# Rework of the projection phase and per-tile sums in a raw-engine two-relation GNN kernel: on-chip gate columns, early first tile, split neighbour and attention sums, new PSUM bank roles

A Trainium2 kernel in raw Bass, reviewed for correctness before it was run.

## The reference

~~~python
import numpy as np
import jax
import jax.numpy as jnp
def _softmax(x, axis=-1):
    return jax.nn.softmax(x, axis=axis)
def _gelu(x):
    return jax.nn.gelu(x, approximate=True)
def _silu(x):
    return jax.nn.silu(x)
def _sigmoid(x):
    return jax.nn.sigmoid(x)
def _layernorm(x, axis=-1, eps=1e-05):
    m = jnp.mean(x, axis=axis, keepdims=True)
    v = jnp.var(x, axis=axis, keepdims=True)
    return (x - m) / jnp.sqrt(v + eps)
def _scatter_add(tgt, idx, src, axis=0):
    return tgt.at[idx].add(src)
def _segment_sum(src, seg, n):
    return jax.ops.segment_sum(src, seg, n)
kernel_name = 'mk_adj_resnorm_d1_adj_r2_a66e38'
def setup_inputs(seed: int=0):
    np.random.seed(seed)
    _w = jnp.asarray
    def _rec_inputs():
        import jax
        import jax.numpy as jnp
        _gk = jax.random.key(seed)
        x = -0.0005963 + 1.001 * jax.random.normal(jax.random.fold_in(_gk, 1), (2048, 256), jnp.float32)
        _w = (1.0 + jnp.arange(2048, dtype=jnp.float32)) ** (-0.5)
        _w = _w / _w.mean()
        _pij = jnp.clip(0.0078125 * _w[:, None] * _w[None, :], 0.0, 1.0)
        _a = jax.random.uniform(jax.random.fold_in(_gk, 2), (2048, 2048)) < _pij
        _af = _a.astype(jnp.float32)
        adj = _af
        return (x, adj)
    x, adj = _rec_inputs()
    def _L0_gnn_setup():
        import jax, jax.numpy as jnp
        import numpy as np
        N = 3072
        D_IN = 256
        D_OUT = 256
        DENSITY = 0.005
        key = jax.random.key(seed)
        ks = jax.random.split(key, 12)
        x = jax.random.normal(ks[0], (N, D_IN), dtype=jnp.float32)
        adj_a = (jax.random.uniform(ks[1], (N, N)) < DENSITY).astype(jnp.float32)
        adj_b = (jax.random.uniform(ks[2], (N, N)) < DENSITY).astype(jnp.float32)
        W_sa = jax.random.normal(ks[3], (D_IN, D_OUT), dtype=jnp.float32) * (1.414 / np.sqrt(D_IN + D_OUT))
        a_sa = jax.random.normal(ks[4], (1, 2 * D_OUT), dtype=jnp.float32) * (1.414 / np.sqrt(1 + 2 * D_OUT))
        stdv = 1.0 / np.sqrt(D_OUT)
        W_gcnb = jax.random.uniform(ks[5], (D_IN, D_OUT), minval=-stdv, maxval=stdv, dtype=jnp.float32)
        b_gcnb = jax.random.uniform(ks[6], (D_OUT,), minval=-stdv, maxval=stdv, dtype=jnp.float32)
        s = 1.0 / np.sqrt(2 * D_IN)
        Wa = jax.random.uniform(ks[7], (1, 2 * D_IN), minval=-s, maxval=s, dtype=jnp.float32)
        ba = jax.random.uniform(ks[8], (1,), minval=-s, maxval=s, dtype=jnp.float32)
        Wb = jax.random.uniform(ks[9], (1, 2 * D_IN), minval=-s, maxval=s, dtype=jnp.float32)
        bb = jax.random.uniform(ks[10], (1,), minval=-s, maxval=s, dtype=jnp.float32)
        return {'x': x, 'adj_a': adj_a, 'adj_b': adj_b, 'W_sa': W_sa, 'a_sa': a_sa, 'W_gcnb': W_gcnb, 'b_gcnb': b_gcnb, 'Wa': Wa, 'ba': ba, 'Wb': Wb, 'bb': bb}
    _L0_gnn_all = _L0_gnn_setup()
    _L0_gnn_in = {k: v for k, v in _L0_gnn_all.items() if k in ('W_sa', 'a_sa', 'W_gcnb', 'b_gcnb', 'Wa', 'ba', 'Wb', 'bb')}
    del _L0_gnn_all
    return {'x': x, 'adj': adj, 'L0_gnn_W_sa': _L0_gnn_in['W_sa'], 'L0_gnn_a_sa': _L0_gnn_in['a_sa'], 'L0_gnn_W_gcnb': _L0_gnn_in['W_gcnb'], 'L0_gnn_b_gcnb': _L0_gnn_in['b_gcnb'], 'L0_gnn_Wa': _L0_gnn_in['Wa'], 'L0_gnn_ba': _L0_gnn_in['ba'], 'L0_gnn_Wb': _L0_gnn_in['Wb'], 'L0_gnn_bb': _L0_gnn_in['bb']}
def reference(x, adj, L0_gnn_W_sa, L0_gnn_a_sa, L0_gnn_W_gcnb, L0_gnn_b_gcnb, L0_gnn_Wa, L0_gnn_ba, L0_gnn_Wb, L0_gnn_bb):
    import jax
    import jax.numpy as jnp
    def _L0_gnn_ref(x, adj_a, adj_b, W_sa, a_sa, W_gcnb, b_gcnb, Wa, ba, Wb, bb):
        import jax, jax.numpy as jnp
        import numpy as np
        N = 3072
        D_IN = 256
        D_OUT = 256
        DENSITY = 0.005
        type_sum_a = adj_a @ x
        type_sum_b = adj_b @ x
        attn_a = jax.nn.sigmoid(jnp.concatenate([type_sum_a, x], axis=1) @ Wa.T + ba)
        attn_b = jax.nn.sigmoid(jnp.concatenate([type_sum_b, x], axis=1) @ Wb.T + bb)
        h = x @ W_sa
        Hd = h.shape[1]
        s_left = h @ a_sa[0, :Hd]
        s_right = h @ a_sa[0, Hd:]
        scores = s_left[:, None] + s_right[None, :]
        e = jnp.where(adj_a != 0, jnp.exp(-jax.nn.leaky_relu(scores, 0.01)), 0.0)
        attn = e / (jnp.sum(e, axis=1, keepdims=True) + 1e-05)
        x_a = attn @ h
        x_b = adj_b @ (x @ W_gcnb) + b_gcnb
        return jax.nn.sigmoid(attn_a * x_a + attn_b * x_b)
    x = _layernorm(x + _L0_gnn_ref(x, adj, adj, L0_gnn_W_sa, L0_gnn_a_sa, L0_gnn_W_gcnb, L0_gnn_b_gcnb, L0_gnn_Wa, L0_gnn_ba, L0_gnn_Wb, L0_gnn_bb), axis=-1)
    return x
_drawn_inputs = setup_inputs
def setup_inputs(seed=0):
    import zlib
    import numpy as np
    out = dict(_drawn_inputs(seed))
    spreads = {}
    factors = {'L0_gnn_a_sa': 3.375, 'L0_gnn_b_gcnb': 8.0, 'L0_gnn_Wa': 3.152}
    for name, (base, spread) in spreads.items():
        noise = np.random.default_rng([zlib.crc32(name.encode()), seed]).standard_normal(out[name].shape)
        drawn = base * np.exp(spread * noise) if base else spread * noise
        out[name] = jnp.asarray(drawn.astype(out[name].dtype))
    for name, factor in factors.items():
        out[name] = (out[name] * factor).astype(out[name].dtype)
    return out
~~~

## The kernel before

This version passed the check below.

~~~python
import concourse.bass as bass
from concourse import mybir
from contextlib import ExitStack
def gated_two_relation_gnn_kernel(
    nc: bass.Bass,
    x: bass.AP,
    adj: bass.AP,
    W_sa: bass.AP,
    a_sa: bass.AP,
    W_g: bass.AP,
    b_g: bass.AP,
    Wa: bass.AP,
    ba: bass.AP,
    Wb: bass.AP,
    bb: bass.AP,
    out: bass.AP,
):
    fp32 = mybir.dt.float32
    f32r = mybir.dt.float32r
    u8 = mybir.dt.uint8
    ALU = mybir.AluOpType
    ACT = mybir.ActivationFunctionType
    AX = mybir.AxisListType
    P = 128
    N, D = x.shape
    NT = N // P
    NC = D // P
    PACK = 4
    NB = NT // PACK
    EW = D + 2
    MW = D + 2
    GW = D + 4
    SLOPE = 0.01
    EPS_DEN, EPS_LN = 1e-05, 1e-05
    x_v = x.rearrange("(b p q) d -> p b (q d)", b=NB, q=PACK)
    adj_v = adj.rearrange("(b p q) j -> b q p j", b=NB, q=PACK)
    out_v = out.rearrange("(b p q) d -> b q p d", b=NB, q=PACK)
    ctx = ExitStack()
    with ctx:
        def sb(name, shape, dt=fp32):
            return ctx.enter_context(nc.sbuf_tensor(name, shape, dt))
        def pb(name):
            return ctx.enter_context(nc.psum_tensor(name, [P, 512], fp32))
        def sem(name):
            return ctx.enter_context(nc.semaphore(name))
        xs = sb("xs", [P, NT, D])
        wsa = sb("wsa", [P, NC, EW])
        wg = sb("wg", [P, NC, GW])
        a_bc = sb("a_bc", [P, 2, D])
        bg_bc = sb("bg_bc", [P, D])
        gate_bias = sb("gate_bias", [P, 2])
        adj_in = sb("adj_in", [P, 2, N])
        ident = sb("ident", [P, P])
        ones = sb("ones", [P, P])
        eps = sb("eps", [P, 1])
        minus_half = sb("minus_half", [P, 1])
        x_slot = sb("x_slot", [P, 2, D])
        xT = sb("xT", [P, 2, NC, P])
        hD = sb("hD", [P, NT, EW])
        xw_hi = sb("xw_hi", [P, NT, MW], f32r)
        xw_lo = sb("xw_lo", [P, NT, MW], f32r)
        s_rl = sb("s_rl", [P, NT, 2])
        dc = sb("dc", [P, NT, 2])
        gate_own = sb("gate_own", [P, NT, 2])
        wprod = sb("wprod", [P, 2 * NC, D])
        sl_sq = sb("sl_sq", [P, 2, P])
        sl_bc = sb("sl_bc", [P, NT, P])
        mask8 = sb("mask8", [P, 2, N], u8)
        maskT = sb("maskT", [P, 2, NT, P], f32r)
        su = sb("su", [P, NT, P])
        sg = sb("sg", [P, NT, P])
        eT = sb("eT", [P, 2, NT, P])
        gz = sb("gz", [P, 2])
        gt = sb("gt", [P, 2])
        gate = sb("gate", [P, 2])
        den = sb("den", [P, 1])
        rden = sb("rden", [P, 1])
        coef = sb("coef", [P, 1])
        xb_bias = sb("xb_bias", [P, D])
        xb_gated = sb("xb_gated", [P, D])
        mix = sb("mix", [P, D])
        tmix = sb("tmix", [P, D])
        res = sb("res", [P, D])
        stats = sb("stats", [P, 6])
        mean_var = sb("mean_var", [P, 2])
        var_eps = sb("var_eps", [P, 1])
        rstd = sb("rstd", [P, 1])
        y = sb("y", [P, 2, D])
        pT = [pb("pT0"), pb("pT1")]
        pE = [pb("pE0"), pb("pE1")]
        pM = [pb("pM0"), pb("pM1")]
        pS = [pb("pS0"), pb("pS1")]
        x_in = [sem(f"x_in{b}") for b in range(NB)]
        w_in = sem("w_in")
        small_in = sem("small_in")
        adj_arrived = [sem("adj_arrived0"), sem("adj_arrived1")]
        zeros_set = sem("zeros_set")
        const = sem("const")
        wprod_done = sem("wprod_done")
        wcol_done = sem("wcol_done")
        x_slot_full = sem("x_slot_full")
        xT_made = sem("xT_made")
        xT_copied = sem("xT_copied")
        proj_done = sem("proj_done")
        dc_done = sem("dc_done")
        hi_done = sem("hi_done")
        sq_done = sem("sq_done")
        pE_read = sem("pE_read")
        pM_read = sem("pM_read")
        hD_col_done = sem("hD_col_done")
        slT_made = sem("slT_made")
        sl_bc_done = sem("sl_bc_done")
        encoded = sem("encoded")
        maskT_made = sem("maskT_made")
        decoded = sem("decoded")
        su_done = sem("su_done")
        sg_done = sem("sg_done")
        eT_done = sem("eT_done")
        sums_done = sem("sums_done")
        gz_done = sem("gz_done")
        gt_done = sem("gt_done")
        gate_done = sem("gate_done")
        den_done = sem("den_done")
        rden_done = sem("rden_done")
        coef_done = sem("coef_done")
        xb_bias_done = sem("xb_bias_done")
        xb_gated_done = sem("xb_gated_done")
        mix_done = sem("mix_done")
        tmix_done = sem("tmix_done")
        res_done = sem("res_done")
        stats_done = sem("stats_done")
        var_done = sem("var_done")
        var_eps_done = sem("var_eps_done")
        rstd_done = sem("rstd_done")
        y_done = sem("y_done")
        y_out = [sem("y_out0"), sem("y_out1")]
        block = ctx.enter_context(nc.Block())
        def steps(eng, first, last, body):
            pairs = (last - first) // 2
            if pairs > 1:
                with eng.Fori(0, pairs) as r:
                    for t in (first, first + 1):
                        body(r * 2 + t, t % 2, r + t // 2)
            else:
                for t in range(first, first + 2 * pairs):
                    body(t, t % 2, t // 2)
            if (last - first) % 2:
                body(last - 1, (last - 1) % 2, (last - 1) // 2)
        def from_tile(t, n):
            return not isinstance(t, int) or t >= n
        @block.sync
        def _(sp):
            for b in range(NB):
                sp.dma_start(xs[:, PACK * b:PACK * (b + 1), :].rearrange("p q d -> p (q d)"),
                             x_v[:, b, :]).then_inc(x_in[b], 16)
            def load(b, q):
                sp.dma_start(adj_in[:, q % 2, :], adj_v[b, q]).then_inc(adj_arrived[q % 2], 16)
            def store(b, q):
                sp.wait_ge(y_done, b * PACK + (q + 1))
                sp.dma_start(out_v[b, q], y[:, q % 2, :]).then_inc(y_out[q % 2], 16)
            load(0, 0)
            load(0, 1)
            for q in range(2, PACK):
                sp.wait_ge(encoded, q - 1)
                load(0, q)
            with sp.Fori(0, NB - 1) as b:
                for q in range(PACK):
                    sp.wait_ge(encoded, b * PACK + (q + PACK - 1))
                    load(b + 1, q)
                    store(b, q)
            for q in range(PACK):
                store(NB - 1, q)
            for slot in range(2):
                sp.wait_ge(y_out[slot], 16 * (NT // 2))
        @block.gpsimd
        def _(pool):
            nc.gpsimd.memset(ident[:], 0.0).then_inc(zeros_set, 1)
            pool.wait_ge(zeros_set, 1)
            nc.gpsimd.affine_select(out=ident[:], in_=ident[:], compare_op=ALU.not_equal, fill=1.0,
                                    base=0, pattern=[[-1, P]], channel_multiplier=1).then_inc(const, 1)
            nc.gpsimd.memset(ones[:], 1.0).then_inc(const, 1)
            nc.gpsimd.memset(eps[:], EPS_LN).then_inc(const, 1)
            nc.gpsimd.memset(minus_half[:], -0.5).then_inc(const, 1)
            nc.gpsimd.memset(hD[:, :, D + 1], 0.0).then_inc(const, 1)
            def fill_slot(k, slot, _):
                if from_tile(k, 2):
                    pool.wait_ge(xT_made, k - 1)
                nc.gpsimd.tensor_copy(x_slot[:, slot, :], xs[:, k, :]).then_inc(x_slot_full, 1)
            for b in range(NB):
                pool.wait_ge(x_in[b], 16)
                if b == 0:
                    fill_slot(0, 0, 0)
                    fill_slot(1, 1, 0)
                    steps(pool, 2, PACK, fill_slot)
                else:
                    steps(pool, PACK * b, PACK * (b + 1), fill_slot)
            def inverse_deviation(t, *_):
                pool.wait_ge(var_done, t + 1)
                nc.gpsimd.tensor_tensor(var_eps[:], mean_var[:, 1:2], eps[:], ALU.add).then_inc(var_eps_done, 1)
                pool.wait_ge(var_eps_done, t + 1)
                nc.gpsimd.tensor_tensor(rstd[:], var_eps[:], minus_half[:], ALU.pow).then_inc(rstd_done, 1)
            pool.wait_ge(const, 5)
            steps(pool, 0, NT, inverse_deviation)
        @block.scalar
        def _(act):
            act.dma_start(wsa[:, :, 0:D], W_sa.rearrange("(c p) n -> p c n", p=P)).then_inc(w_in, 16)
            act.dma_start(a_bc[:].rearrange("p s n -> p (s n)"), a_sa.to_broadcast([P, 2 * D])).then_inc(w_in, 16)
            act.dma_start(wg[:, :, 0:D], W_g.rearrange("(c p) n -> p c n", p=P)).then_inc(w_in, 16)
            with nc.allow_non_contiguous_dma(reason="columns of 128 weights"):
                for n, w in enumerate((Wa, Wb)):
                    for half in range(2):
                        col = D + 2 * half + n
                        act.dma_start(wg[:, :, col], w[0, half * D:(half + 1) * D].rearrange("(c p) -> p c", p=P)
                                      ).then_inc(w_in, 16)
            act.dma_start(bg_bc[:], b_g.rearrange("(o n) -> o n", o=1).to_broadcast([P, D])).then_inc(small_in, 16)
            act.dma_start(gate_bias[:, 0:1], ba.rearrange("(o n) -> o n", o=1).to_broadcast([P, 1])).then_inc(small_in, 16)
            act.dma_start(gate_bias[:, 1:2], bb.rearrange("(o n) -> o n", o=1).to_broadcast([P, 1])).then_inc(small_in, 16)
            def projected(k, slot, _):
                act.wait_ge(proj_done, k + 1)
                nc.scalar.activation(dc[:, k, :], pE[slot][:, D:D + 2], ACT.Exp, scale=-SLOPE).then_inc(dc_done, 1)
                nc.scalar.activation(xw_hi[:, k, :], pM[slot][:, 0:MW], ACT.Copy).then_inc(hi_done, 1)
            def keep_sl(k, slot, _):
                act.wait_ge(slT_made, k + 1)
                nc.scalar.activation(sl_bc[:, k, :], pS[slot][:, 0:P], ACT.Copy).then_inc(sl_bc_done, 1)
            def projected_and_keep(k, slot, half):
                projected(k, slot, half)
                keep_sl(k - 1, 1 - slot, half)
            projected(0, 0, 0)
            steps(act, 1, NT, projected_and_keep)
            keep_sl(NT - 1, 1, 0)
            def decode(t, slot):
                act.wait_ge(maskT_made, t + 1)
                if from_tile(t, 2):
                    act.wait_ge(sums_done, t - 1)
                nc.scalar.activation(
                    maskT[:, slot].rearrange("p (b q) i -> p b q i", q=PACK),
                    pT[slot][:, :].bitcast(u8).rearrange("p (b i q) -> p b q i", b=NB, q=PACK),
                    ACT.Copy, bias=-1.0).then_inc(decoded, 1)
            def exponentials(t):
                act.wait_ge(su_done, t + 1)
                if from_tile(t, 1):
                    act.wait_ge(eT_done, t)
                nc.scalar.activation(sg[:].rearrange("p k i -> p (k i)"), su[:].rearrange("p k i -> p (k i)"),
                                     ACT.Exp, scale=SLOPE - 1.0).then_inc(sg_done, 1)
            def gates(t):
                act.wait_ge(gz_done, t + 1)
                nc.scalar.activation(gt[:], gz[:], ACT.Tanh, scale=0.5).then_inc(gt_done, 1)
            def squash(t):
                act.wait_ge(mix_done, t + 1)
                nc.scalar.activation(tmix[:], mix[:], ACT.Tanh, scale=0.5).then_inc(tmix_done, 1)
            decode(0, 0)
            exponentials(0)
            decode(1, 1)
            exponentials(1)
            def beside_sums(t, slot, _):
                decode(t + 1, 1 - slot)
                gates(t - 1)
                exponentials(t + 1)
                squash(t - 1)
            steps(act, 1, NT - 1, beside_sums)
            for t in (NT - 2, NT - 1):
                gates(t)
                squash(t)
        @block.vector
        def _(dve):
            dve.wait_ge(w_in, 16 * 7)
            n = 0
            for c in range(NC):
                for side, col in ((1, D), (0, D + 1)):
                    nc.vector.tensor_tensor(wprod[:, n, :], wsa[:, c, 0:D], a_bc[:, side, :], ALU.mult).then_inc(wprod_done, 1)
                    n += 1
                    dve.wait_ge(wprod_done, n)
                    nc.vector.reduce_sum(wsa[:, c, col:col + 1], wprod[:, n - 1, :], axis=AX.X).then_inc(wcol_done, 1)
            def copy_xT(k, slot):
                dve.wait_ge(xT_made, k + 1)
                if from_tile(k, 2):
                    dve.wait_ge(proj_done, k - 1)
                nc.vector.tensor_copy(xT[:, slot].rearrange("p c i -> p (c i)"), pT[slot][:, 0:D]).then_inc(xT_copied, 1)
            def projected(k, slot):
                dve.wait_ge(dc_done, k + 1)
                if from_tile(k, 2):
                    dve.wait_ge(slT_made, k - 1)
                nc.vector.tensor_scalar(sl_sq[:, slot, :], ones[:], pE[slot][:, D + 1:D + 2], None,
                                        ALU.mult).then_inc(sq_done, 1)
                nc.vector.tensor_scalar(hD[:, k, 0:D], pE[slot][:, 0:D], dc[:, k, 0:1], None, ALU.mult)
                nc.vector.tensor_copy(s_rl[:, k, :], pE[slot][:, D:D + 2]).then_inc(pE_read, 1)
                dve.wait_ge(hi_done, k + 1)
                nc.vector.tensor_tensor(xw_lo[:, k, :], pM[slot][:, 0:MW], xw_hi[:, k, :].bitcast(fp32), ALU.subtract)
                nc.vector.tensor_tensor(gate_own[:, k, :], pM[slot][:, MW:GW], gate_bias[:], ALU.add).then_inc(pM_read, 1)
            def copy_and_projected(k, slot, _):
                copy_xT(k + 1, 1 - slot)
                projected(k, slot)
            def encode(t, slot, half):
                dve.wait_ge(adj_arrived[slot], half * 16 + 16)
                if from_tile(t, 2):
                    dve.wait_ge(maskT_made, t - 1)
                nc.vector.tensor_scalar(mask8[:, slot, :], adj_in[:, slot, :], 0.0, 1.0,
                                        ALU.not_equal, ALU.add).then_inc(encoded, 1)
            dve.wait_ge(const, 5)
            dve.wait_ge(small_in, 48)
            copy_xT(0, 0)
            copy_and_projected(0, 0, 0)
            copy_and_projected(1, 1, 0)
            steps(dve, 2, NT // 2, copy_and_projected)
            encode(0, 0, 0)
            steps(dve, NT // 2, NT - 1, copy_and_projected)
            encode(1, 1, 0)
            projected(NT - 1, 1)
            nc.vector.tensor_copy(hD[:, :, D], dc[:, :, 0]).then_inc(hD_col_done, 1)
            dve.wait_ge(pE_read, NT)
            dve.wait_ge(pM_read, NT)
            dve.wait_ge(sl_bc_done, NT)
            def add_s(t):
                if from_tile(t, 1):
                    dve.wait_ge(sg_done, t)
                nc.vector.tensor_tensor(su[:], sl_bc[:, t, :].unsqueeze(1).to_broadcast([P, NT, P]),
                                        s_rl[:, :, 0].unsqueeze(2).to_broadcast([P, NT, P]), ALU.add).then_inc(su_done, 1)
            def weigh(t, slot):
                dve.wait_ge(sg_done, t + 1)
                dve.wait_ge(decoded, t + 1)
                if from_tile(t, 2):
                    dve.wait_ge(sums_done, t - 1)
                flat = "p k i -> p (k i)"
                nc.vector.scalar_tensor_tensor(eT[:, slot].rearrange(flat), sg[:].rearrange(flat), 1.0,
                                               maskT[:, slot].bitcast(fp32).rearrange(flat),
                                               ALU.min, ALU.mult).then_inc(eT_done, 1)
            def gate_logits(t, slot):
                dve.wait_ge(sums_done, t + 1)
                nc.vector.tensor_tensor(gz[:], pM[slot][:, D:D + 2], gate_own[:, t, :], ALU.add).then_inc(gz_done, 1)
                nc.vector.tensor_scalar(den[:], pE[slot][:, D:D + 1], dc[:, t, 1:2], EPS_DEN,
                                        ALU.mult, ALU.add).then_inc(den_done, 1)
                dve.wait_ge(den_done, t + 1)
                nc.vector.reciprocal(rden[:], den[:]).then_inc(rden_done, 1)
            def mix_sums(t, slot):
                dve.wait_ge(gt_done, t + 1)
                nc.vector.tensor_scalar(gate[:], gt[:], 0.5, 0.5, ALU.mult, ALU.add).then_inc(gate_done, 1)
                dve.wait_ge(gate_done, t + 1)
                dve.wait_ge(rden_done, t + 1)
                nc.vector.tensor_scalar(coef[:], gate[:, 0:1], dc[:, t, 1:2], rden[:, 0:1],
                                        ALU.mult, ALU.mult).then_inc(coef_done, 1)
                nc.vector.tensor_scalar(xb_bias[:], bg_bc[:], gate[:, 1:2], None, ALU.mult).then_inc(xb_bias_done, 1)
                dve.wait_ge(xb_bias_done, t + 1)
                nc.vector.scalar_tensor_tensor(xb_gated[:], pM[slot][:, 0:D], gate[:, 1:2], xb_bias[:],
                                               ALU.mult, ALU.add).then_inc(xb_gated_done, 1)
                dve.wait_ge(coef_done, t + 1)
                dve.wait_ge(xb_gated_done, t + 1)
                nc.vector.scalar_tensor_tensor(mix[:], pE[slot][:, 0:D], coef[:, 0:1], xb_gated[:],
                                               ALU.mult, ALU.add).then_inc(mix_done, 1)
            def residual(t):
                dve.wait_ge(tmix_done, t + 1)
                nc.vector.scalar_tensor_tensor(res[:], tmix[:], 0.5, xs[:, t, :], ALU.mult, ALU.add).then_inc(res_done, 1)
                dve.wait_ge(res_done, t + 1)
                nc.vector.bn_stats(stats[:], res[:]).then_inc(stats_done, 1)
            def variance(t):
                nc.vector.bn_aggr(mean_var[:], stats[:]).then_inc(var_done, 1)
            def normalise(t, slot, half):
                dve.wait_ge(rstd_done, t + 1)
                if from_tile(t, 2):
                    dve.wait_ge(y_out[slot], half * 16)
                nc.vector.tensor_scalar(y[:, slot, :], res[:], mean_var[:, 0:1], rstd[:, 0:1],
                                        ALU.subtract, ALU.mult).then_inc(y_done, 1)
            add_s(0)
            weigh(0, 0)
            add_s(1)
            encode(2, 0, 1)
            weigh(1, 1)
            def beside_sums(t, slot, half):
                add_s(t + 1)
                if from_tile(t, 2):
                    normalise(t - 2, slot, half - 1)
                gate_logits(t - 1, 1 - slot)
                mix_sums(t - 1, 1 - slot)
                if not isinstance(t, int) or t + 2 < NT:
                    encode(t + 2, slot, half + 1)
                residual(t - 1)
                dve.wait_ge(stats_done, t)
                weigh(t + 1, 1 - slot)
                variance(t - 1)
            for t in (1, 2, 3):
                beside_sums(t, t % 2, t // 2)
            steps(dve, 4, NT - 2, beside_sums)
            beside_sums(NT - 2, 0, NT // 2 - 1)
            normalise(NT - 3, 1, NT // 2 - 2)
            for t in (NT - 2, NT - 1):
                gate_logits(t, t % 2)
                mix_sums(t, t % 2)
                residual(t)
                dve.wait_ge(stats_done, t + 1)
                variance(t)
                normalise(t, t % 2, t // 2)
        @block.tensor
        def _(pe):
            def transpose_x(k, slot):
                pe.wait_ge(x_slot_full, k + 1)
                if from_tile(k, 2):
                    pe.wait_ge(xT_copied, k - 1)
                for c in range(NC):
                    last = nc.tensor.transpose(pT[slot][:, c * P:(c + 1) * P], x_slot[:, slot, c * P:(c + 1) * P], ident[:])
                last.then_inc(xT_made, 1)
            def project(k, slot):
                pe.wait_ge(xT_copied, k + 1)
                if from_tile(k, 2):
                    pe.wait_ge(pE_read, k - 1)
                    pe.wait_ge(pM_read, k - 1)
                for c in range(NC):
                    nc.tensor.matmul(pE[slot][:, 0:EW], xT[:, slot, c, :], wsa[:, c, :], start=c == 0, stop=c == NC - 1)
                for c in range(NC):
                    last = nc.tensor.matmul(pM[slot][:, 0:GW], xT[:, slot, c, :], wg[:, c, :],
                                            start=c == 0, stop=c == NC - 1)
                last.then_inc(proj_done, 1)
            def transpose_sl(k, slot):
                pe.wait_ge(sq_done, k + 1)
                if from_tile(k, 2):
                    pe.wait_ge(sl_bc_done, k - 1)
                nc.tensor.transpose(pS[slot][:, 0:P], sl_sq[:, slot, :], ident[:]).then_inc(slT_made, 1)
            def all_three(k, slot, _):
                transpose_x(k + 1, 1 - slot)
                project(k, slot)
                transpose_sl(k - 1, 1 - slot)
            pe.wait_ge(const, 5)
            transpose_x(0, 0)
            transpose_x(1, 1)
            pe.wait_ge(w_in, 16 * 7)
            pe.wait_ge(wcol_done, 2 * NC)
            project(0, 0)
            all_three(1, 1, 0)
            all_three(2, 0, 1)
            steps(pe, 3, NT - 1, all_three)
            project(NT - 1, 1)
            transpose_sl(NT - 2, 0)
            transpose_sl(NT - 1, 1)
            def transpose_mask(t, slot):
                pe.wait_ge(encoded, t + 1)
                if from_tile(t, 2):
                    pe.wait_ge(decoded, t - 1)
                words = mask8[:, slot, :].bitcast(fp32)
                for b in range(NB):
                    last = nc.tensor.transpose(pT[slot][:, b * P:(b + 1) * P], words[:, b * P:(b + 1) * P], ident[:])
                last.then_inc(maskT_made, 1)
            def sums(t, slot):
                pe.wait_ge(decoded, t + 1)
                pe.wait_ge(eT_done, t + 1)
                if from_tile(t, 2):
                    pe.wait_ge(mix_done, t - 1)
                for k in range(NT):
                    ends = dict(start=k == 0, stop=k == NT - 1)
                    nc.tensor.matmul(pE[slot][:, 0:EW], eT[:, slot, k, :], hD[:, k, :], **ends)
                    nc.tensor.matmul(pM[slot][:, 0:MW], maskT[:, slot, k, :], xw_hi[:, k, :], start=k == 0, stop=False)
                    last = nc.tensor.matmul(pM[slot][:, 0:MW], maskT[:, slot, k, :], xw_lo[:, k, :],
                                            start=False, stop=k == NT - 1)
                last.then_inc(sums_done, 1)
            pe.wait_ge(xT_copied, NT)
            transpose_mask(0, 0)
            transpose_mask(1, 1)
            pe.wait_ge(hD_col_done, 1)
            pe.wait_ge(hi_done, NT)
            pe.wait_ge(pM_read, NT)
            sums(0, 0)
            def transposes_and_sums(t, slot, _):
                transpose_mask(t + 1, 1 - slot)
                sums(t, slot)
            steps(pe, 1, NT - 1, transposes_and_sums)
            sums(NT - 1, 1)
_INS = ['x', 'adj', 'L0_gnn_W_sa', 'L0_gnn_a_sa', 'L0_gnn_W_gcnb', 'L0_gnn_b_gcnb', 'L0_gnn_Wa', 'L0_gnn_ba',
        'L0_gnn_Wb', 'L0_gnn_bb']
_OUT_SHAPE, _OUT_DTYPE = (2048, 256), 'float32'
def kernel(**inputs):
    import numpy as _np
    import concourse.bacc as _bacc
    from concourse import mybir as _mybir
    from concourse.bass_utils import run_bass_kernel_spmd as _run
    nc = _bacc.Bacc("TRN2", target_bir_lowering=False, num_devices=1)
    arrays, args = {}, []
    for name in _INS:
        a = _np.ascontiguousarray(inputs[name])
        arrays[f"in_{name}_dram"] = a
        args.append(nc.dram_tensor(f"in_{name}_dram", a.shape, _mybir.dt.from_np(a.dtype), kind="ExternalInput").ap())
    args.append(nc.dram_tensor("out_dram", _OUT_SHAPE, _mybir.dt.from_np(_np.dtype(_OUT_DTYPE)),
                               kind="ExternalOutput").ap())
    gated_two_relation_gnn_kernel(nc, *args)
    r = _run(nc, [arrays], core_ids=[0])
    return r.results[0]["out_dram"]
~~~

## The change

The change shortens the start-up and the hand-over from the projection phase to the tile loop. Gate weights arrive as four contiguous rows and are turned into columns by two small matmuls, replacing scattered column DMAs. The first tile's mask and exponentials are produced while projections still run, in freed PSUM banks. Each tile's sums are split into a neighbour part and an attention part with their own semaphores, so gate work can start before the attention matmuls finish.

~~~diff
--- before.py
+++ after.py
@@ -26,11 +26,11 @@
     NT = N // P
     NC = D // P
     PACK = 4
     NB = NT // PACK
-    EW = D + 2
+    EW = D + 1
     MW = D + 2
-    GW = D + 4
+    HW = D + 4
     SLOPE = 0.01
     EPS_DEN, EPS_LN = 1e-05, 1e-05
     x_v = x.rearrange("(b p q) d -> p b (q d)", b=NB, q=PACK)
     adj_v = adj.rearrange("(b p q) j -> b q p j", b=NB, q=PACK)
@@ -43,10 +43,11 @@
             return ctx.enter_context(nc.psum_tensor(name, [P, 512], fp32))
         def sem(name):
             return ctx.enter_context(nc.semaphore(name))
         xs = sb("xs", [P, NT, D])
-        wsa = sb("wsa", [P, NC, EW])
-        wg = sb("wg", [P, NC, GW])
+        wsa = sb("wsa", [P, NC, HW])
+        wg = sb("wg", [P, NC, MW])
+        gate_rows = sb("gate_rows", [4, D])
         a_bc = sb("a_bc", [P, 2, D])
         bg_bc = sb("bg_bc", [P, D])
         gate_bias = sb("gate_bias", [P, 2])
         adj_in = sb("adj_in", [P, 2, N])
@@ -55,14 +56,14 @@
         eps = sb("eps", [P, 1])
         minus_half = sb("minus_half", [P, 1])
         x_slot = sb("x_slot", [P, 2, D])
         xT = sb("xT", [P, 2, NC, P])
-        hD = sb("hD", [P, NT, EW])
+        hD = sb("hD", [P, NT, EW + 1])
         xw_hi = sb("xw_hi", [P, NT, MW], f32r)
         xw_lo = sb("xw_lo", [P, NT, MW], f32r)
-        s_rl = sb("s_rl", [P, NT, 2])
-        dc = sb("dc", [P, NT, 2])
+        s_own = sb("s_own", [P, NT, 4])
         gate_own = sb("gate_own", [P, NT, 2])
+        sr_neg = sb("sr_neg", [P, NT, 1])
         wprod = sb("wprod", [P, 2 * NC, D])
         sl_sq = sb("sl_sq", [P, 2, P])
         sl_bc = sb("sl_bc", [P, NT, P])
         mask8 = sb("mask8", [P, 2, N], u8)
@@ -88,11 +89,15 @@
         y = sb("y", [P, 2, D])
         pT = [pb("pT0"), pb("pT1")]
         pE = [pb("pE0"), pb("pE1")]
         pM = [pb("pM0"), pb("pM1")]
-        pS = [pb("pS0"), pb("pS1")]
+        pS = pb("pS")
+        pU = pb("pU")
+        pMask = [pU, pT[1]]
         x_in = [sem(f"x_in{b}") for b in range(NB)]
-        w_in = sem("w_in")
+        rows_in = sem("rows_in")
+        wsa_in = sem("wsa_in")
+        wg_in = sem("wg_in")
         small_in = sem("small_in")
         adj_arrived = [sem("adj_arrived0"), sem("adj_arrived1")]
         zeros_set = sem("zeros_set")
         const = sem("const")
@@ -101,23 +106,29 @@
         x_slot_full = sem("x_slot_full")
         xT_made = sem("xT_made")
         xT_copied = sem("xT_copied")
         proj_done = sem("proj_done")
+        gate_cols_made = sem("gate_cols_made")
+        gate_cols_copied = sem("gate_cols_copied")
         dc_done = sem("dc_done")
+        sr_neg_done = sem("sr_neg_done")
+        gate_own_done = sem("gate_own_done")
         hi_done = sem("hi_done")
         sq_done = sem("sq_done")
         pE_read = sem("pE_read")
         pM_read = sem("pM_read")
-        hD_col_done = sem("hD_col_done")
         slT_made = sem("slT_made")
         sl_bc_done = sem("sl_bc_done")
         encoded = sem("encoded")
         maskT_made = sem("maskT_made")
         decoded = sem("decoded")
         su_done = sem("su_done")
         sg_done = sem("sg_done")
+        sg0_done = sem("sg0_done")
+        eT0_done = sem("eT0_done")
         eT_done = sem("eT_done")
-        sums_done = sem("sums_done")
+        nbr_done = sem("nbr_done")
+        att_done = sem("att_done")
         gz_done = sem("gz_done")
         gt_done = sem("gt_done")
         gate_done = sem("gate_done")
         den_done = sem("den_done")
@@ -180,9 +191,8 @@
                                     base=0, pattern=[[-1, P]], channel_multiplier=1).then_inc(const, 1)
             nc.gpsimd.memset(ones[:], 1.0).then_inc(const, 1)
             nc.gpsimd.memset(eps[:], EPS_LN).then_inc(const, 1)
             nc.gpsimd.memset(minus_half[:], -0.5).then_inc(const, 1)
-            nc.gpsimd.memset(hD[:, :, D + 1], 0.0).then_inc(const, 1)
             def fill_slot(k, slot, _):
                 if from_tile(k, 2):
                     pool.wait_ge(xT_made, k - 1)
                 nc.gpsimd.tensor_copy(x_slot[:, slot, :], xs[:, k, :]).then_inc(x_slot_full, 1)
@@ -198,60 +208,72 @@
                 pool.wait_ge(var_done, t + 1)
                 nc.gpsimd.tensor_tensor(var_eps[:], mean_var[:, 1:2], eps[:], ALU.add).then_inc(var_eps_done, 1)
                 pool.wait_ge(var_eps_done, t + 1)
                 nc.gpsimd.tensor_tensor(rstd[:], var_eps[:], minus_half[:], ALU.pow).then_inc(rstd_done, 1)
-            pool.wait_ge(const, 5)
+            pool.wait_ge(const, 4)
             steps(pool, 0, NT, inverse_deviation)
         @block.scalar
         def _(act):
-            act.dma_start(wsa[:, :, 0:D], W_sa.rearrange("(c p) n -> p c n", p=P)).then_inc(w_in, 16)
-            act.dma_start(a_bc[:].rearrange("p s n -> p (s n)"), a_sa.to_broadcast([P, 2 * D])).then_inc(w_in, 16)
-            act.dma_start(wg[:, :, 0:D], W_g.rearrange("(c p) n -> p c n", p=P)).then_inc(w_in, 16)
-            with nc.allow_non_contiguous_dma(reason="columns of 128 weights"):
-                for n, w in enumerate((Wa, Wb)):
-                    for half in range(2):
-                        col = D + 2 * half + n
-                        act.dma_start(wg[:, :, col], w[0, half * D:(half + 1) * D].rearrange("(c p) -> p c", p=P)
-                                      ).then_inc(w_in, 16)
+            for n, w in enumerate((Wa, Wb)):
+                act.dma_start(gate_rows[n:n + 3:2, :], w.rearrange("o (s n) -> (o s) n", s=2)).then_inc(rows_in, 16)
+            act.dma_start(wsa[:, :, 0:D], W_sa.rearrange("(c p) n -> p c n", p=P)).then_inc(wsa_in, 16)
+            act.dma_start(a_bc[:].rearrange("p s n -> p (s n)"), a_sa.to_broadcast([P, 2 * D])).then_inc(wsa_in, 16)
+            act.dma_start(wg[:, :, 0:D], W_g.rearrange("(c p) n -> p c n", p=P)).then_inc(wg_in, 16)
             act.dma_start(bg_bc[:], b_g.rearrange("(o n) -> o n", o=1).to_broadcast([P, D])).then_inc(small_in, 16)
             act.dma_start(gate_bias[:, 0:1], ba.rearrange("(o n) -> o n", o=1).to_broadcast([P, 1])).then_inc(small_in, 16)
             act.dma_start(gate_bias[:, 1:2], bb.rearrange("(o n) -> o n", o=1).to_broadcast([P, 1])).then_inc(small_in, 16)
-            def projected(k, slot, _):
+            act.wait_ge(gate_cols_made, 1)
+            cols = pU[:, 0:4 * NC].rearrange("p (c n) -> p c n", c=NC)
+            nc.scalar.activation(wg[:, :, D:D + 2], cols[:, :, 0:2], ACT.Copy).then_inc(gate_cols_copied, 1)
+            nc.scalar.activation(wsa[:, :, D + 2:D + 4], cols[:, :, 2:4], ACT.Copy).then_inc(gate_cols_copied, 1)
+            def projected(k, slot):
                 act.wait_ge(proj_done, k + 1)
-                nc.scalar.activation(dc[:, k, :], pE[slot][:, D:D + 2], ACT.Exp, scale=-SLOPE).then_inc(dc_done, 1)
+                nc.scalar.activation(hD[:, k, D:D + 2], pE[slot][:, D:D + 2], ACT.Exp, scale=-SLOPE).then_inc(dc_done, 1)
                 nc.scalar.activation(xw_hi[:, k, :], pM[slot][:, 0:MW], ACT.Copy).then_inc(hi_done, 1)
-            def keep_sl(k, slot, _):
+            def keep_sl(k):
                 act.wait_ge(slT_made, k + 1)
-                nc.scalar.activation(sl_bc[:, k, :], pS[slot][:, 0:P], ACT.Copy).then_inc(sl_bc_done, 1)
-            def projected_and_keep(k, slot, half):
-                projected(k, slot, half)
-                keep_sl(k - 1, 1 - slot, half)
-            projected(0, 0, 0)
-            steps(act, 1, NT, projected_and_keep)
-            keep_sl(NT - 1, 1, 0)
+                nc.scalar.activation(sl_bc[:, k, :], pS[:, 0:P], ACT.Copy).then_inc(sl_bc_done, 1)
+            def exponentials_0(k):
+                act.wait_ge(sr_neg_done, k + 1)
+                nc.scalar.activation(sg[:, k, :], sl_bc[:, 0, :], ACT.Exp, bias=sr_neg[:, k, :],
+                                     scale=SLOPE - 1.0).then_inc(sg0_done, 1)
+            def projected_and_last(k, slot, _):
+                projected(k, slot)
+                keep_sl(k - 1)
+                exponentials_0(k - 1)
             def decode(t, slot):
                 act.wait_ge(maskT_made, t + 1)
                 if from_tile(t, 2):
-                    act.wait_ge(sums_done, t - 1)
+                    act.wait_ge(att_done, t - 1)
                 nc.scalar.activation(
                     maskT[:, slot].rearrange("p (b q) i -> p b q i", q=PACK),
-                    pT[slot][:, :].bitcast(u8).rearrange("p (b i q) -> p b q i", b=NB, q=PACK),
+                    pMask[slot][:, :].bitcast(u8).rearrange("p (b i q) -> p b q i", b=NB, q=PACK),
                     ACT.Copy, bias=-1.0).then_inc(decoded, 1)
             def exponentials(t):
-                act.wait_ge(su_done, t + 1)
-                if from_tile(t, 1):
-                    act.wait_ge(eT_done, t)
+                act.wait_ge(su_done, t)
+                if from_tile(t, 2):
+                    act.wait_ge(eT_done, t - 1)
+                else:
+                    act.wait_ge(eT0_done, NB)
                 nc.scalar.activation(sg[:].rearrange("p k i -> p (k i)"), su[:].rearrange("p k i -> p (k i)"),
                                      ACT.Exp, scale=SLOPE - 1.0).then_inc(sg_done, 1)
             def gates(t):
                 act.wait_ge(gz_done, t + 1)
                 nc.scalar.activation(gt[:], gz[:], ACT.Tanh, scale=0.5).then_inc(gt_done, 1)
             def squash(t):
                 act.wait_ge(mix_done, t + 1)
                 nc.scalar.activation(tmix[:], mix[:], ACT.Tanh, scale=0.5).then_inc(tmix_done, 1)
+            projected(0, 0)
+            projected(1, 1)
+            keep_sl(0)
+            act.wait_ge(sl_bc_done, 1)
+            exponentials_0(0)
+            steps(act, 2, NT // 2, projected_and_last)
             decode(0, 0)
-            exponentials(0)
+            steps(act, NT // 2, NT, projected_and_last)
+            exponentials_0(NT - 1)
             decode(1, 1)
+            keep_sl(NT - 1)
             exponentials(1)
             def beside_sums(t, slot, _):
                 decode(t + 1, 1 - slot)
                 gates(t - 1)
@@ -262,9 +284,9 @@
                 gates(t)
                 squash(t)
         @block.vector
         def _(dve):
-            dve.wait_ge(w_in, 16 * 7)
+            dve.wait_ge(wsa_in, 32)
             n = 0
             for c in range(NC):
                 for side, col in ((1, D), (0, D + 1)):
                     nc.vector.tensor_tensor(wprod[:, n, :], wsa[:, c, 0:D], a_bc[:, side, :], ALU.mult).then_inc(wprod_done, 1)
@@ -281,13 +303,15 @@
                 if from_tile(k, 2):
                     dve.wait_ge(slT_made, k - 1)
                 nc.vector.tensor_scalar(sl_sq[:, slot, :], ones[:], pE[slot][:, D + 1:D + 2], None,
                                         ALU.mult).then_inc(sq_done, 1)
-                nc.vector.tensor_scalar(hD[:, k, 0:D], pE[slot][:, 0:D], dc[:, k, 0:1], None, ALU.mult)
-                nc.vector.tensor_copy(s_rl[:, k, :], pE[slot][:, D:D + 2]).then_inc(pE_read, 1)
+                nc.vector.tensor_scalar(sr_neg[:, k, :], pE[slot][:, D:D + 1], SLOPE - 1.0, None,
+                                        ALU.mult).then_inc(sr_neg_done, 1)
+                nc.vector.tensor_scalar(hD[:, k, 0:D], pE[slot][:, 0:D], hD[:, k, D:D + 1], None, ALU.mult)
+                nc.vector.tensor_copy(s_own[:, k, :], pE[slot][:, D:HW]).then_inc(pE_read, 1)
                 dve.wait_ge(hi_done, k + 1)
-                nc.vector.tensor_tensor(xw_lo[:, k, :], pM[slot][:, 0:MW], xw_hi[:, k, :].bitcast(fp32), ALU.subtract)
-                nc.vector.tensor_tensor(gate_own[:, k, :], pM[slot][:, MW:GW], gate_bias[:], ALU.add).then_inc(pM_read, 1)
+                nc.vector.tensor_tensor(xw_lo[:, k, :], pM[slot][:, 0:MW], xw_hi[:, k, :].bitcast(fp32),
+                                        ALU.subtract).then_inc(pM_read, 1)
             def copy_and_projected(k, slot, _):
                 copy_xT(k + 1, 1 - slot)
                 projected(k, slot)
             def encode(t, slot, half):
@@ -295,56 +319,65 @@
                 if from_tile(t, 2):
                     dve.wait_ge(maskT_made, t - 1)
                 nc.vector.tensor_scalar(mask8[:, slot, :], adj_in[:, slot, :], 0.0, 1.0,
                                         ALU.not_equal, ALU.add).then_inc(encoded, 1)
-            dve.wait_ge(const, 5)
+            dve.wait_ge(const, 4)
             dve.wait_ge(small_in, 48)
             copy_xT(0, 0)
             copy_and_projected(0, 0, 0)
             copy_and_projected(1, 1, 0)
-            steps(dve, 2, NT // 2, copy_and_projected)
+            steps(dve, 2, NT // 2 - 2, copy_and_projected)
             encode(0, 0, 0)
-            steps(dve, NT // 2, NT - 1, copy_and_projected)
+            steps(dve, NT // 2 - 2, NT - 1, copy_and_projected)
             encode(1, 1, 0)
             projected(NT - 1, 1)
-            nc.vector.tensor_copy(hD[:, :, D], dc[:, :, 0]).then_inc(hD_col_done, 1)
+            dve.wait_ge(decoded, 1)
+            for b in range(NB):
+                dve.wait_ge(sg0_done, PACK * (b + 1))
+                part = slice(PACK * b, PACK * (b + 1))
+                last = nc.vector.scalar_tensor_tensor(
+                    eT[:, 0, part].rearrange("p k i -> p (k i)"), sg[:, part].rearrange("p k i -> p (k i)"), 1.0,
+                    maskT[:, 0, part].bitcast(fp32).rearrange("p k i -> p (k i)"), ALU.min, ALU.mult)
+                last.then_inc(eT0_done, 1)
             dve.wait_ge(pE_read, NT)
-            dve.wait_ge(pM_read, NT)
-            dve.wait_ge(sl_bc_done, NT)
+            nc.vector.tensor_tensor(gate_own[:], s_own[:, :, 2:4],
+                                    gate_bias[:].unsqueeze(1).to_broadcast([P, NT, 2]), ALU.add).then_inc(gate_own_done, 1)
             def add_s(t):
-                if from_tile(t, 1):
-                    dve.wait_ge(sg_done, t)
+                dve.wait_ge(sl_bc_done, t + 1)
+                if from_tile(t, 2):
+                    dve.wait_ge(sg_done, t - 1)
                 nc.vector.tensor_tensor(su[:], sl_bc[:, t, :].unsqueeze(1).to_broadcast([P, NT, P]),
-                                        s_rl[:, :, 0].unsqueeze(2).to_broadcast([P, NT, P]), ALU.add).then_inc(su_done, 1)
+                                        s_own[:, :, 0].unsqueeze(2).to_broadcast([P, NT, P]), ALU.add).then_inc(su_done, 1)
             def weigh(t, slot):
-                dve.wait_ge(sg_done, t + 1)
+                dve.wait_ge(sg_done, t)
                 dve.wait_ge(decoded, t + 1)
                 if from_tile(t, 2):
-                    dve.wait_ge(sums_done, t - 1)
+                    dve.wait_ge(att_done, t - 1)
                 flat = "p k i -> p (k i)"
                 nc.vector.scalar_tensor_tensor(eT[:, slot].rearrange(flat), sg[:].rearrange(flat), 1.0,
                                                maskT[:, slot].bitcast(fp32).rearrange(flat),
                                                ALU.min, ALU.mult).then_inc(eT_done, 1)
             def gate_logits(t, slot):
-                dve.wait_ge(sums_done, t + 1)
+                dve.wait_ge(nbr_done, t + 1)
                 nc.vector.tensor_tensor(gz[:], pM[slot][:, D:D + 2], gate_own[:, t, :], ALU.add).then_inc(gz_done, 1)
-                nc.vector.tensor_scalar(den[:], pE[slot][:, D:D + 1], dc[:, t, 1:2], EPS_DEN,
-                                        ALU.mult, ALU.add).then_inc(den_done, 1)
-                dve.wait_ge(den_done, t + 1)
-                nc.vector.reciprocal(rden[:], den[:]).then_inc(rden_done, 1)
-            def mix_sums(t, slot):
+            def gated_neighbours(t, slot):
                 dve.wait_ge(gt_done, t + 1)
                 nc.vector.tensor_scalar(gate[:], gt[:], 0.5, 0.5, ALU.mult, ALU.add).then_inc(gate_done, 1)
                 dve.wait_ge(gate_done, t + 1)
-                dve.wait_ge(rden_done, t + 1)
-                nc.vector.tensor_scalar(coef[:], gate[:, 0:1], dc[:, t, 1:2], rden[:, 0:1],
-                                        ALU.mult, ALU.mult).then_inc(coef_done, 1)
                 nc.vector.tensor_scalar(xb_bias[:], bg_bc[:], gate[:, 1:2], None, ALU.mult).then_inc(xb_bias_done, 1)
                 dve.wait_ge(xb_bias_done, t + 1)
                 nc.vector.scalar_tensor_tensor(xb_gated[:], pM[slot][:, 0:D], gate[:, 1:2], xb_bias[:],
                                                ALU.mult, ALU.add).then_inc(xb_gated_done, 1)
+            def mix_sums(t, slot):
+                dve.wait_ge(att_done, t + 1)
+                nc.vector.tensor_scalar(den[:], pE[slot][:, D:D + 1], hD[:, t, D + 1:D + 2], EPS_DEN,
+                                        ALU.mult, ALU.add).then_inc(den_done, 1)
+                dve.wait_ge(den_done, t + 1)
+                nc.vector.reciprocal(rden[:], den[:]).then_inc(rden_done, 1)
+                dve.wait_ge(rden_done, t + 1)
+                nc.vector.tensor_scalar(coef[:], gate[:, 0:1], hD[:, t, D + 1:D + 2], rden[:, 0:1],
+                                        ALU.mult, ALU.mult).then_inc(coef_done, 1)
                 dve.wait_ge(coef_done, t + 1)
-                dve.wait_ge(xb_gated_done, t + 1)
                 nc.vector.scalar_tensor_tensor(mix[:], pE[slot][:, 0:D], coef[:, 0:1], xb_gated[:],
                                                ALU.mult, ALU.add).then_inc(mix_done, 1)
             def residual(t):
                 dve.wait_ge(tmix_done, t + 1)
@@ -358,18 +391,18 @@
                 if from_tile(t, 2):
                     dve.wait_ge(y_out[slot], half * 16)
                 nc.vector.tensor_scalar(y[:, slot, :], res[:], mean_var[:, 0:1], rstd[:, 0:1],
                                         ALU.subtract, ALU.mult).then_inc(y_done, 1)
-            add_s(0)
-            weigh(0, 0)
             add_s(1)
             encode(2, 0, 1)
+            dve.wait_ge(gate_own_done, 1)
             weigh(1, 1)
             def beside_sums(t, slot, half):
                 add_s(t + 1)
+                gate_logits(t - 1, 1 - slot)
                 if from_tile(t, 2):
                     normalise(t - 2, slot, half - 1)
-                gate_logits(t - 1, 1 - slot)
+                gated_neighbours(t - 1, 1 - slot)
                 mix_sums(t - 1, 1 - slot)
                 if not isinstance(t, int) or t + 2 < NT:
                     encode(t + 2, slot, half + 1)
                 residual(t - 1)
@@ -382,8 +415,9 @@
             beside_sums(NT - 2, 0, NT // 2 - 1)
             normalise(NT - 3, 1, NT // 2 - 2)
             for t in (NT - 2, NT - 1):
                 gate_logits(t, t % 2)
+                gated_neighbours(t, t % 2)
                 mix_sums(t, t % 2)
                 residual(t)
                 dve.wait_ge(stats_done, t + 1)
                 variance(t)
@@ -402,66 +436,86 @@
                 if from_tile(k, 2):
                     pe.wait_ge(pE_read, k - 1)
                     pe.wait_ge(pM_read, k - 1)
                 for c in range(NC):
-                    nc.tensor.matmul(pE[slot][:, 0:EW], xT[:, slot, c, :], wsa[:, c, :], start=c == 0, stop=c == NC - 1)
+                    nc.tensor.matmul(pE[slot][:, 0:HW], xT[:, slot, c, :], wsa[:, c, :], start=c == 0, stop=c == NC - 1)
                 for c in range(NC):
-                    last = nc.tensor.matmul(pM[slot][:, 0:GW], xT[:, slot, c, :], wg[:, c, :],
+                    last = nc.tensor.matmul(pM[slot][:, 0:MW], xT[:, slot, c, :], wg[:, c, :],
                                             start=c == 0, stop=c == NC - 1)
                 last.then_inc(proj_done, 1)
             def transpose_sl(k, slot):
                 pe.wait_ge(sq_done, k + 1)
-                if from_tile(k, 2):
-                    pe.wait_ge(sl_bc_done, k - 1)
-                nc.tensor.transpose(pS[slot][:, 0:P], sl_sq[:, slot, :], ident[:]).then_inc(slT_made, 1)
+                if from_tile(k, 1):
+                    pe.wait_ge(sl_bc_done, k)
+                nc.tensor.transpose(pS[:, 0:P], sl_sq[:, slot, :], ident[:]).then_inc(slT_made, 1)
             def all_three(k, slot, _):
                 transpose_x(k + 1, 1 - slot)
                 project(k, slot)
                 transpose_sl(k - 1, 1 - slot)
-            pe.wait_ge(const, 5)
-            transpose_x(0, 0)
-            transpose_x(1, 1)
-            pe.wait_ge(w_in, 16 * 7)
-            pe.wait_ge(wcol_done, 2 * NC)
-            project(0, 0)
-            all_three(1, 1, 0)
-            all_three(2, 0, 1)
-            steps(pe, 3, NT - 1, all_three)
-            project(NT - 1, 1)
-            transpose_sl(NT - 2, 0)
-            transpose_sl(NT - 1, 1)
             def transpose_mask(t, slot):
                 pe.wait_ge(encoded, t + 1)
                 if from_tile(t, 2):
                     pe.wait_ge(decoded, t - 1)
                 words = mask8[:, slot, :].bitcast(fp32)
                 for b in range(NB):
-                    last = nc.tensor.transpose(pT[slot][:, b * P:(b + 1) * P], words[:, b * P:(b + 1) * P], ident[:])
+                    last = nc.tensor.transpose(pMask[slot][:, b * P:(b + 1) * P], words[:, b * P:(b + 1) * P], ident[:])
                 last.then_inc(maskT_made, 1)
-            def sums(t, slot):
+            def neighbour_sums(t, slot):
                 pe.wait_ge(decoded, t + 1)
-                pe.wait_ge(eT_done, t + 1)
-                if from_tile(t, 2):
-                    pe.wait_ge(mix_done, t - 1)
+                if from_tile(t, 2):
+                    pe.wait_ge(xb_gated_done, t - 1)
                 for k in range(NT):
-                    ends = dict(start=k == 0, stop=k == NT - 1)
-                    nc.tensor.matmul(pE[slot][:, 0:EW], eT[:, slot, k, :], hD[:, k, :], **ends)
+                    if isinstance(t, int) and t == 0 and k == NT - 1:
+                        pe.wait_ge(hi_done, NT)
+                        pe.wait_ge(pM_read, NT)
                     nc.tensor.matmul(pM[slot][:, 0:MW], maskT[:, slot, k, :], xw_hi[:, k, :], start=k == 0, stop=False)
                     last = nc.tensor.matmul(pM[slot][:, 0:MW], maskT[:, slot, k, :], xw_lo[:, k, :],
                                             start=False, stop=k == NT - 1)
-                last.then_inc(sums_done, 1)
+                last.then_inc(nbr_done, 1)
+            def attention_sums(t, slot):
+                if from_tile(t, 1):
+                    pe.wait_ge(eT_done, t)
+                if from_tile(t, 2):
+                    pe.wait_ge(mix_done, t - 1)
+                for k in range(NT):
+                    if isinstance(t, int) and t == 0 and k % PACK == 0:
+                        pe.wait_ge(eT0_done, k // PACK + 1)
+                    last = nc.tensor.matmul(pE[slot][:, 0:EW], eT[:, slot, k, :], hD[:, k, 0:EW],
+                                            start=k == 0, stop=k == NT - 1)
+                last.then_inc(att_done, 1)
+            def beside_copies(t, slot, _):
+                transpose_mask(t + 1, 1 - slot)
+                neighbour_sums(t, slot)
+                attention_sums(t, slot)
+            pe.wait_ge(const, 4)
+            pe.wait_ge(rows_in, 32)
+            for c in range(NC):
+                last = nc.tensor.matmul(pU[:, 4 * c:4 * c + 4], gate_rows[0:4, c * P:(c + 1) * P], ident[0:4, 0:4],
+                                        start=True, stop=True)
+            last.then_inc(gate_cols_made, 1)
+            transpose_x(0, 0)
+            transpose_x(1, 1)
+            pe.wait_ge(wg_in, 16)
+            pe.wait_ge(wcol_done, 2 * NC)
+            pe.wait_ge(gate_cols_copied, 2)
+            project(0, 0)
+            all_three(1, 1, 0)
+            steps(pe, 2, NT // 2, all_three)
+            transpose_mask(0, 0)
+            steps(pe, NT // 2, NT - 1, all_three)
+            project(NT - 1, 1)
             pe.wait_ge(xT_copied, NT)
-            transpose_mask(0, 0)
             transpose_mask(1, 1)
-            pe.wait_ge(hD_col_done, 1)
-            pe.wait_ge(hi_done, NT)
-            pe.wait_ge(pM_read, NT)
-            sums(0, 0)
-            def transposes_and_sums(t, slot, _):
-                transpose_mask(t + 1, 1 - slot)
-                sums(t, slot)
-            steps(pe, 1, NT - 1, transposes_and_sums)
-            sums(NT - 1, 1)
+            transpose_sl(NT - 2, 0)
+            pe.wait_ge(pE_read, NT - 1)
+            pe.wait_ge(pM_read, NT - 1)
+            neighbour_sums(0, 0)
+            transpose_sl(NT - 1, 1)
+            attention_sums(0, 0)
+            beside_copies(1, 1, 0)
+            steps(pe, 2, NT - 1, beside_copies)
+            neighbour_sums(NT - 1, 1)
+            attention_sums(NT - 1, 1)
 _INS = ['x', 'adj', 'L0_gnn_W_sa', 'L0_gnn_a_sa', 'L0_gnn_W_gcnb', 'L0_gnn_b_gcnb', 'L0_gnn_Wa', 'L0_gnn_ba',
         'L0_gnn_Wb', 'L0_gnn_bb']
 _OUT_SHAPE, _OUT_DTYPE = (2048, 256), 'float32'
 def kernel(**inputs):
~~~

## The check

The check is the build for the chip, then a run in the instruction-level simulator with its race detector on. The run must end, and the outputs must be finite and agree with the reference within bounds. The ways it can end:

A. it passes
B. a data race: two accesses to the same memory (SBUF, PSUM or DRAM) that nothing orders, a PSUM bank conflict among them
C. a semaphore race: a wait that different increments can meet, or an increment or clear that is not ordered with a wait and can change what the wait sees
D. deadlock or hang: instructions wait on each other for ever, whether the build finds the cycle, the simulator stops, or the run times out
E. NaN or inf turns up in an output or on the way
F. wrong values: finite, but they differ from the reference by more than the check allows
G. a read of memory that was never written or still holds another tile's data, or an access out of bounds
H. the build refuses the kernel: no space, an operand or instruction that the hardware rules do not allow, or a check of the builder such as low-precision accumulation
I. the chip stops the program with an error

## The review, before the run

**PSUM banks.** There are eight one-bank tensors: pT×2, pE×2, pM×2, pS, pU.
- `pMask = [pU, pT[1]]`. pU first holds the gate columns. ACT reads them, and PE waits `gate_cols_copied, 2` long before `transpose_mask(0, 0)`. pT[1] is reused only after `pe.wait_ge(xT_copied, NT)`. Later mask transposes wait `decoded >= t-1`.
- pS is now single. `transpose_sl(k)` waits `sl_bc_done >= k`, so tile k-1 has been copied out. `sl_sq` keeps two slots behind `slT_made >= k-1`.
- Two `start=True` matmuls share pU. By the Trainium skill's PSUM page, a start clears the bits and leaves the data, and each group is one matmul. The x transposes already pack a bank this way.
- pM[0] for tile 0: `pM_read >= 15` covers project(14). The last k waits `hi_done` and `pM_read` at 16, which also frees pM[1].
- pE[0]: `pE_read >= 15`. pE[1] at tile 1 is covered through `eT_done >= 1`, since weigh(1) follows DVE's `pE_read, NT` wait.
- In the loop, pM reuse waits `xb_gated_done >= t-1`, after both pM readers. pE reuse waits `mix_done >= t-1`.
- ACT and DVE do not meet in a bank. DVE waits `dc_done` before pE and `hi_done` before pM.

**Shifted counts.** Tile 0 no longer increments su_done, sg_done or eT_done.
- add_s(t) makes su_done = t, and exponentials wait `su_done, t`.
- weigh waits `sg_done, t`. add_s waits `sg_done, t-1`. attention_sums waits `eT_done, t`. All agree.
- exponentials(1) overwrites sg only after `eT0_done, NB`.
- sg0_done reaches 16: k=0, then 1..14 from the two loops (k=2..7 and 8..15, minus one), then 15. DVE waits 4, 8, 12, 16.
- const drops to 4 along with the removed memset, and all three waits say 4.

**SBUF reuse.**
- decode(t) waits `att_done >= t-1`. attention_sums(t-2) follows its neighbour sums and had waited for weigh, or for all four eT0 parts at tile 0, so both maskT readers are done.
- The eT slot waits on att_done. The mask8 slot waits on maskT_made.
- `mix` no longer waits xb_gated_done, but coef_done comes from a later DVE instruction. The passing version already lets a later DVE increment cover earlier DVE writes (hD, xw_lo).
- PE does not wait wsa_in directly. It reaches it through `wcol_done, 4`, as xs already reached DVE through other engines.

**Deadlock.**
- encode(0) sits after DVE k=5. PE needs it after all_three(7), whose project(7) needs the copy in DVE k=6. ACT's decode(0) comes after k=7 and needs slT_made 7, which PE gives before transpose_mask(0).
- At the end, ACT's keep_sl(15) needs transpose_sl(15), which follows neighbour_sums(0). That needs only decoded 1, hi_done 16 and pM_read 16, all given earlier.
- exponentials(1) follows keep_sl(15) and needs su_done 1 and eT0_done 4. Neither depends on it.
- Loop: weigh(t+1) needs decode(t+1), which needs att(t-1) and the mask transpose ahead of neighbour_sums(t). No cycle.

**Layout and values.**
- gate_rows become Wa-sum, Wb-sum, Wa-own, Wb-own. Columns 0:2 go to wg and 2:4 to wsa, so `s_own[:, :, 2:4]` are the own logits.
- hD column D is the right factor and D+1 the left one. EW=257 includes the denominator column and leaves out D+1.
- Tile 0 computes exp(-0.99·s_left + sr_neg) with sr_neg = -0.99·s_right, the same formula.
- Every column of wsa, wg, hD, sg and s_own that is read has been written. SBUF totals roughly 160 KiB per partition, within the SBUF page's roughly 208 KiB.

**Least trust:** `gate_rows[n:n + 3:2, :]`, a partition-stepped DMA destination. The step is in dim 0, the dimension from which the skill's DMA page says the partition is taken, and the rows {0,2} and {1,3} are disjoint. Next is the loop-indexed `bias=sr_neg[:, k, :]`, though DVE already uses loop-indexed pointer scalars.

Chances: A 82, B 6, C 1, D 3, E 1, F 2, G 1, H 4, I 0.

Forecast: A

## The result

The version passed the check.

## An earlier try

An earlier version of this change failed with a semaphore race:

~~~text
SemaphoreRace: DVE (I-519) waits for semaphore $105 w_in >= 32, which can be met by Activation (I-282) (incremented it to 16), Activation (I-283) (incremented it to 32) and also by Activation (I-283) (incremented it to 32), Activation (I-284) (incremented it to 48): on hardware the wait may pass after either.
~~~

From that version to this one:

~~~diff
--- before.py
+++ after.py
@@ -95,7 +95,8 @@
         pMask = [pU, pT[1]]
         x_in = [sem(f"x_in{b}") for b in range(NB)]
         rows_in = sem("rows_in")
-        w_in = sem("w_in")
+        wsa_in = sem("wsa_in")
+        wg_in = sem("wg_in")
         small_in = sem("small_in")
         adj_arrived = [sem("adj_arrived0"), sem("adj_arrived1")]
         zeros_set = sem("zeros_set")
@@ -214,9 +215,9 @@
         def _(act):
             for n, w in enumerate((Wa, Wb)):
                 act.dma_start(gate_rows[n:n + 3:2, :], w.rearrange("o (s n) -> (o s) n", s=2)).then_inc(rows_in, 16)
-            act.dma_start(wsa[:, :, 0:D], W_sa.rearrange("(c p) n -> p c n", p=P)).then_inc(w_in, 16)
-            act.dma_start(a_bc[:].rearrange("p s n -> p (s n)"), a_sa.to_broadcast([P, 2 * D])).then_inc(w_in, 16)
-            act.dma_start(wg[:, :, 0:D], W_g.rearrange("(c p) n -> p c n", p=P)).then_inc(w_in, 16)
+            act.dma_start(wsa[:, :, 0:D], W_sa.rearrange("(c p) n -> p c n", p=P)).then_inc(wsa_in, 16)
+            act.dma_start(a_bc[:].rearrange("p s n -> p (s n)"), a_sa.to_broadcast([P, 2 * D])).then_inc(wsa_in, 16)
+            act.dma_start(wg[:, :, 0:D], W_g.rearrange("(c p) n -> p c n", p=P)).then_inc(wg_in, 16)
             act.dma_start(bg_bc[:], b_g.rearrange("(o n) -> o n", o=1).to_broadcast([P, D])).then_inc(small_in, 16)
             act.dma_start(gate_bias[:, 0:1], ba.rearrange("(o n) -> o n", o=1).to_broadcast([P, 1])).then_inc(small_in, 16)
             act.dma_start(gate_bias[:, 1:2], bb.rearrange("(o n) -> o n", o=1).to_broadcast([P, 1])).then_inc(small_in, 16)
@@ -284,7 +285,7 @@
                 squash(t)
         @block.vector
         def _(dve):
-            dve.wait_ge(w_in, 32)
+            dve.wait_ge(wsa_in, 32)
             n = 0
             for c in range(NC):
                 for side, col in ((1, D), (0, D + 1)):
@@ -493,7 +494,7 @@
             last.then_inc(gate_cols_made, 1)
             transpose_x(0, 0)
             transpose_x(1, 1)
-            pe.wait_ge(w_in, 48)
+            pe.wait_ge(wg_in, 16)
             pe.wait_ge(wcol_done, 2 * NC)
             pe.wait_ge(gate_cols_copied, 2)
             project(0, 0)
~~~

## Why

The shown runs decide one place. The earlier try put three weight loads on one semaphore, in the order wsa, a_bc, wg, 48 in all. DVE waited for 32 of that. The tool refused it: `DVE (I-519) waits for semaphore $105 w_in >= 32, which can be met by` two different pairs of increments. The Trainium skill's "DMA: Bandwidth & Descriptors" page says completion does not follow issue order. So a_bc and wg could satisfy the wait while wsa was still landing, and the `wprod` products would read it too early.

The passing version gives each wait on these start-up loads the whole count of its semaphore:
- `dve.wait_ge(wsa_in, 32)` covers two loads of 16.
- `pe.wait_ge(wg_in, 16)` covers one load.
- `pe.wait_ge(rows_in, 32)` covers two loads.
- `dve.wait_ge(small_in, 48)` covers three loads.

The version before the change also shared `w_in`, but both its waits asked for `16 * 7`, the total. The diff from the earlier try touches nothing but these semaphores.

The other risky places hold by reading, and the pass agrees with them. The slips named below are not run.

- **pU, gate columns then masks.** PE passes `pe.wait_ge(gate_cols_copied, 2)` before `project(0, 0)`, well before `transpose_mask(0, 0)`. A wait for 1 would leave the second ACT copy unordered with the projection that reads wsa.
- **Single pS.** `pe.wait_ge(sl_bc_done, k)` means tile k-1 has been copied out. The old count, `k - 1`, would let a transpose overwrite a tile still being read.
- **First exponentials.** `exponentials_0` reads `sl_bc[:, 0, :]`, which ACT itself wrote. `act.wait_ge(sl_bc_done, 1)` orders the two.
- **sg handed from tile 0 to tile 1.** `exponentials(1)` takes the branch `act.wait_ge(eT0_done, NB)`, so all four DVE parts have read sg. `sg0_done` reaches 16: k = 0, then 1 to 6, 7 to 14, and 15. DVE's last wait is for 16.
- **Tile counts moved by one.** Tile 0 adds nothing to `su_done`, `sg_done` or `eT_done`, so tile t waits for t, as in `dve.wait_ge(sg_done, t)`. Keeping `t + 1` in `weigh` would ask for an increment that ACT gives only after a later `add_s`. That `add_s` stands behind `weigh` in DVE's code, so both would stop.
- **Last projected tile.** `neighbour_sums(0, 0)` starts after fifteen tiles and waits for `hi_done` and `pM_read` at NT just before k = 15. `hD[:, 15]` reaches PE through the fourth `eT0_done`, issued on DVE after `projected(NT - 1, 1)`.
- **End of the projections.** PE places `transpose_sl(NT - 1, 1)` after `neighbour_sums(0, 0)`. That sum's own waits are for `decoded` 1, `hi_done` 16 and `pM_read` 16. ACT gives the first two before `keep_sl(NT - 1)`, and DVE gives the third in `projected(NT - 1, 1)`. No cycle forms.
- **Gate columns.** Rows 0 and 1 hold the halves for the neighbour sums and rows 2 and 3 the own halves. They go to `wg[:, :, D:D + 2]` and `wsa[:, :, D + 2:D + 4]`, which matches `s_own[:, :, 2:4]`. Swapped halves would give finite, wrong gates.

The evidence does not show which of these waits are necessary, since no run leaves one out. Nor does it show how near the values came to the bounds.

## On a chip

The pass does not show a chip accepting the partition-stepped DMA destination `gate_rows[n:n + 3:2, :]`, nor the exactness of the four-row float32 matmuls that turn those rows into columns. Whether the rearranged order saves time there is also open. This rests on the code; no chip run is shown.

## The review in hindsight

The forecast was right. Steps that support it are the count of the shifted semaphores ("Tile 0 no longer increments su_done, sg_done or eT_done") and the code-order trace at the end of the projection phase.

There is one real gap. The review gave a semaphore race a chance of 1 without comparing the weight-load waits with the number of DMAs on each semaphore. It mentions `wsa_in` only to say that PE reaches it through `wcol_done, 4`, which is a question of order and not of count. That was the place where the earlier try failed. Four short sums close it: `wsa_in` 32 of 32, `wg_in` 16 of 16, `rows_in` 32 of 32, `small_in` 48 of 48.

The place it trusted least, the stepped `gate_rows` write, gave no trouble in this run.

## What to carry to other kernels

When a change lets a consumer start after only some of a group of loads, check every wait on the semaphore those loads share. A wait below the total of DMAs that may be in flight together can be met by the wrong ones, as the tool reported for the earlier try. Where groups of DMAs may be in flight together, give each group that is waited for separately its own semaphore, and make each wait equal that group's full count.
